# A change to a kernel

A Trainium2 kernel in raw Bass. Each change is traced through the code before it is run; then its result is given, and at the end why.

## The inputs

From the reference program:

~~~python
kernel_name = 'mk_conv_attn_hybrid_d2_conv_nchw256_r2_608108'
~~~

The reference program's inputs, by name, type and shape:

~~~text
x: float32 [8, 128, 32, 32]
L0_conv_wq: float32 [16, 128]
L0_conv_bq: float32 [16]
L0_conv_wk: float32 [16, 128]
L0_conv_bk: float32 [16]
L0_conv_wv: float32 [128, 128]
L0_conv_bv: float32 [128]
L1_attn_g_in_w: float32 [384, 128]
L1_attn_g_in_b: float32 [384]
L1_attn_g_out_w: float32 [128, 128]
L1_attn_g_out_b: float32 [128]
L1_attn_t_in_w: float32 [384, 128]
L1_attn_t_in_b: float32 [384]
L1_attn_t_out_w: float32 [128, 128]
L1_attn_t_out_b: float32 [128]
L1_attn_fus_w1: float32 [256, 256]
L1_attn_fus_b1: float32 [256]
L1_attn_fus_w2: float32 [128, 256]
L1_attn_fus_b2: float32 [128]
L1_attn_ffn_w1: float32 [256, 128]
L1_attn_ffn_b1: float32 [256]
L1_attn_ffn_w2: float32 [128, 256]
L1_attn_ffn_b2: float32 [128]
L1_attn_gn_g: float32 [128]
L1_attn_gn_b: float32 [128]
L1_attn_fn_g: float32 [128]
L1_attn_fn_b: float32 [128]
L1_ffn_gate_w: float32 [128, 8]
L1_ffn_gate_b: float32 [8]
L1_ffn_w1: float32 [8, 128, 512]
L1_ffn_b1: float32 [8, 512]
L1_ffn_w2: float32 [8, 512, 128]
L1_ffn_b2: float32 [8, 128]
~~~

## The kernel

This version passes the check below. Parts that the changes do not touch are left out, as marked.

~~~python
from contextlib import ExitStack
import numpy as np
import concourse.bass as bass
from concourse import mybir
F32 = mybir.dt.float32
BF16 = mybir.dt.bfloat16
U32 = mybir.dt.uint32
ALU = mybir.AluOpType
ACT = mybir.ActivationFunctionType
AX = mybir.AxisListType
P = 128
B = 8
N = 1024
C = 128
NT = N // P
HT = NT // 2
HN = N // 2
D = 16
HEADS = C // D
QH = 4
# ... lines 21 to 30 left out
KROWS = TERMS * D
KM = KROWS + 3
GROUPS = 2 * NT
TILES = GROUPS * QH
E = 8
# ... lines 36 to 39 left out
ROW = C + 4
# ... lines 41 to 46 left out
NORM_STEPS = HT + 3
# ... lines 48 to 50 left out
HEAD_USES = (
    [("x_tokens", h) for h in range(2)] + [("conv_qk", h) for h in range(2)]
    + [("conv_v", h) for h in range(2)] + [("conv_max", t) for t in range(2 * NT)] + [("conv_guard",)]
# ... lines 54 to 61 stand in the diff
HEAD_TURNS = [(len(HEAD_USES) + 1) // 2, len(HEAD_USES) // 2]
TAIL_USES = (
    [("o_tokens", q, h) for q in range(QUADS) for h in range(2)]
    + [("o_channels", w, h) for w in range(2) for h in range(2)]
    + [("fuse1", m, h) for h in range(2) for m in range(2)] + [("fuse2", h) for h in range(2)]
    + [("x1_channels", h) for h in range(2)]
    + [("ffn1", m, h) for h in range(2) for m in range(2)] + [("ffn2", h) for h in range(2)]
    + [("n2_channels", h) for h in range(2)] + [("logits",), ("ranks",)]
# ... lines 70 to 96 stand in the diff
    for n in range(TILES):
        while has_next and done < TILES and n >= 8 and done < (n - 8) * TILES / 48:
            s.append((ahead, ("max_tile", next_quad, done)))
            done += 1
        s.append((0, ("score_tile", quad, n)))
        if n % QH == QH - 1 and n >= QH:
            s.append((0, ("pv_group", quad, n // QH - 1)))
            if n // QH - 1 == NT - 1:
                s.append((0, ("o_copy", quad, 0)))
    if has_next:
# ... lines 107 to 143 stand in the diff
    x_b = x.rearrange("b c h w -> b c (h w)")
    out_b = out.rearrange("b c h w -> b c (h w)")
    parts_d = nc.dram_tensor("parts_d", [B, 3, 3, C, N], BF16).ap()
# ... lines 147 to 152 stand in the diff
    with ctx:
        def sb(name, shape, dt=F32):
            return ctx.enter_context(nc.sbuf_tensor(name, shape, dt))
        def sem(name):
            return ctx.enter_context(nc.semaphore(name))
        bank = [ctx.enter_context(nc.psum_tensor(f"bank{i}", [P, HN], F32)) for i in range(8)]
# ... lines 159 to 162 left out
        tail_ps = bank[7]
# ... lines 164 to 172 left out
        gT = sb("gT", [P, 3, C])
# ... lines 174 to 194 left out
        t_tok = sb("t_tok", [P, NT, C])
        a_tok = sb("a_tok", [P, NT, C])
        a_cm = sb("a_cm", [P, N])
# ... lines 198 to 226 left out
        t_old = sb("t_old", [P, NT, C])
        a_old = sb("a_old", [P, NT, C])
# ... lines 229 to 232 left out
        x1 = sb("x1", [P, NT, C])
        stats2 = sb("stats2", [P, HT, 6])
        mv2 = sb("mv2", [P, HT, 3])
        rstd2 = sb("rstd2", [P, HT])
        rows = sb("rows", [P, NT, ROW])
# ... lines 238 to 269 left out
        weights_filled = sem("weights_filled")
# ... lines 271 to 277 stand in the diff
        split_out = sem("split_out")
# ... lines 279 to 285 left out
        a_made = sem("a_made")
# ... lines 287 to 303 left out
        tail_full = sem("tail_full")
        tail_free = sem("tail_free")
        hid_made = sem("hid_made")
        bias_added = sem("bias_added")
        norm2_step = sem("norm2_step")
        norm2_rstd = sem("norm2_rstd")
        u_normed = sem("u_normed")
# ... lines 311 to 313 left out
        t2_made = sem("t2_made")
        t2_out = sem("t2_out")
        n2_made = sem("n2_made")
# ... lines 317 to 341 left out
        def after(eng, s, count):
            if not isinstance(count, int) or count > 0:
                eng.wait_ge(s, count)
        def head_fill(pe, b, use):
            k = HEAD_BANK[use]
            after(pe, head_free[k], b * HEAD_TURNS[k] + HEAD_TURN[use])
            return head_ps[k], head_full[k]
        def head_read(eng, b, use):
            k = HEAD_BANK[use]
            after(eng, head_full[k], b * HEAD_TURNS[k] + HEAD_TURN[use] + 1)
            return head_ps[k], head_free[k]
        def head_done(eng, b, *uses):
            for use in uses:
                k = HEAD_BANK[use]
                after(eng, head_free[k], b * HEAD_TURNS[k] + HEAD_TURN[use] + 1)
# ... lines 357 to 363 stand in the diff
            def take(order, i):
                for ahead, (name, *args) in order:
# ... lines 366 to 375 stand in the diff
        NAT = [("cqk", None, 2 * D), ("cv", wv, P)]
# ... lines 377 to 400 left out
        def _(sp):
# ... lines 402 to 425 left out
            for dst, src in loads:
                sp.dma_start(dst, src).then_inc(weights_in, 16)
# ... lines 428 to 431 left out
            for e in range(E * CT // NT):
                sp.dma_start(rows_d[e * NT * P:(e + 1) * NT * P, :].rearrange("(t p) r -> p t r", p=P),
                             rows[:, :, :]).then_inc(scratch_zeroed, 16)
            def load_x(b):
                if not (isinstance(b, int) and b == 0):
# ... lines 437 to 448 stand in the diff
                sp.dma_start(parts_d[b, w].rearrange("s c n -> c s n")[0:rows_], parts[0:rows_, :, :])\
# ... lines 450 to 456 stand in the diff
                      .then_inc(cstacks_in, 16)
                    sp.dma_start(ck_stack[D * r:D * r + D, :], parts_d[b, 0, K_PART[r], D:2 * D, :])\
                      .then_inc(cstacks_in, 16)
            def conv_guard(b):
                head_done(sp, b, ("conv_guard",))
                for s in range(3):
                    dst = cq_stack[KROWS + s:KROWS + s + 1, :].rearrange("a (t p) -> a t p", p=P)
                    sp.dma_start(dst, cneg_rows[s * NT:s * NT + NT, :]).then_inc(cguard_in, 16)
            def local_qkv(b, i):
# ... lines 466 to 469 left out
            def global_stacks(b, quad):
# ... lines 471 to 474 left out
                for r in range(TERMS):
                    for w, st, part in ((1, q_stack[quad], Q_PART[r]), (2, k_stack[quad], K_PART[r])):
                        src = parts_d[b, w, part].rearrange("(h d) n -> d h n", d=D)
                        sp.dma_start(st[D * r:D * r + D, :, :], src[:, quad * QH:(quad + 1) * QH, :])\
                          .then_inc(gstacks_in[quad], 16)
            def guard(b, quad):
                after(sp, max_free, b * 2 * (TILES + 1) + (quad + 1) * (TILES + 1))
# ... lines 482 to 488 stand in the diff
                    after(sp, out_, (b + 1) * HT * 32)
                after(sp, scratch_zeroed, SCRATCH_LOADS * 16)
                win = bass.AP(kv_d, (b * (N + 2 * PAD) + 2 * g * P) * 2 * C,
                              [[2 * C, P], [P * 2 * C, 2], [1, WIN * 2 * C]])
                sp.dma_start(kv_win[:, :, :, :].rearrange("p i w c -> p i (w c)"), win).then_inc(kv_in, 16)
                sp.dma_start(ql_tok[:, :, :],
                             ql_d[b, 2 * g * P:(2 * g + 2) * P, :].rearrange("(i p) c -> p i c", p=P))\
                  .then_inc(kv_in, 16)
            def norm_t2(b, h):
                if h == 1:
# ... lines 499 to 507 stand in the diff
                sp.wait_ge(ext_full, e * 3)
# ... lines 509 to 528 left out
        def _(pool):
# ... lines 530 to 567 left out
            pool.memset(stats[:, 0, 0:1], 0.0).then_inc(consts_made, 1)
# ... lines 569 to 581 stand in the diff
                for i in range(2):
# ... lines 583 to 588 stand in the diff
                        lprod[:, i, :, :].rearrange("p w (h d) -> p w h d", d=LD),
# ... lines 590 to 602 stand in the diff
                after(pool, affine_step, b * 6 + h * 1 + 1)
                pool.tensor_tensor(x1[:, t, :], x1[:, t, :], wide(BC["gn_b"]), ALU.add).then_inc(x1_made, 1)
                after(pool, x1_made, b * 2 + h + 1)
# ... lines 606 to 612 stand in the diff
                after(pool, affine_step, b * 6 + 2 + 2 * h + 1)
# ... lines 614 to 621 stand in the diff
                for i in range(NT):
# ... lines 623 to 630 stand in the diff
                    if i * P % HN == 0:
                        pool.wait_ge(t2_out, B * 16)
                        pool.wait_ge(ey_made[c], nth)
                    pool.indirect_dma_start(t2_d, bass.IndirectOffsetOnAxis(ap=token_e[:, i:i + 1], axis=0),
                                            y_e[:, i, :], None, bounds_check=last_token, oob_is_err=False,
                                            compute_op=ALU.add).then_inc(ey_out, 16)
        @block.tensor
        def _(pe):
            mm = nc.tensor.matmul
# ... lines 640 to 691 left out
            def conv_pv(b, i):
# ... lines 693 to 697 left out
                for j in range(NT):
                    last = mm(ps[:, 0:C + 1], cprob[:, j, (i % HT) * P:(i % HT + 1) * P], cv_tok[:, j, :],
                              start=(j == 0), stop=(j == NT - 1))
                last.then_inc(full, 1)
            def a_channels(b, h):
                ps, full = head_fill(pe, b, ("a_channels", h))
                after(pe, a_made, b * 2 + h + 1)
                for i in range(HT):
                    last = turn(ps[:, i * P:(i + 1) * P], a_tok[:, HT * h + i, :])
                last.then_inc(full, 1)
            def global_qk(b, w, h):
                ps, full = head_fill(pe, b, ("global_qk", w, h))
                head_done(pe, b, ("a_channels", h))
                mm(ps[:, :], gT[:, w, :], a_cm[:, h * HN:(h + 1) * HN], start=True, stop=True).then_inc(full, 1)
            def local_qkv(b, i):
# ... lines 713 to 723 stand in the diff
            def max_tile(b, quad, n):
# ... lines 725 to 730 left out
            def guard(b, quad):
# ... lines 732 to 735 left out
            def score_tile(b, quad, n):
# ... lines 737 to 742 left out
                half, j = g // NT, g % NT
                mm(score_ps[n % 2][:, :], k_stack[quad][0:KM, h, j * P:(j + 1) * P],
                   q_stack[quad][0:KM, h, half * HN:(half + 1) * HN], start=True, stop=True).then_inc(score_full, 1)
            def pv_group(b, quad, g):
                half, j = g // NT, g % NT
                after(pe, exp_made, b * 2 * TILES + quad * TILES + g * QH + QH)
# ... lines 749 to 755 stand in the diff
                last.then_inc(pv_made, 1)
            def o_tokens(b, quad, h):
                tail_fill_at(b, ("o_tokens", quad, h))
                after(pe, o_copied, b * 4 + quad * 2 + h + 1)
                for i in range(HT):
                    last = turn(tail_ps[:, i * P:(i + 1) * P], o_raw[:, quad, h, i * P:(i + 1) * P])
                last.then_inc(tail_full, 1)
            def tail_fill_at(b, use):
                after(pe, tail_free, tail_count(b, use))
            def o_channels(b, w, h):
                tail_fill_at(b, ("o_channels", w, h))
                if w == 1 and h == 0:
                    after(pe, ol_made, (b + 1) * 4)
                for i in range(HT):
                    t = HT * h + i
                    src = og_tok[:, t, :, :, :].rearrange("p q h d -> p (q h d)") if w == 0 else ol_tok[:, t, :]
                    last = turn(tail_ps[:, i * P:(i + 1) * P], src)
                last.then_inc(tail_full, 1)
            def fuse1(b, m, h):
                tail_fill_at(b, ("fuse1", m, h))
                for k, w in enumerate((fgT, flT)):
                    last = mm(tail_ps[:, :], w[:, m * C:(m + 1) * C], y_cm[:, k, h * HN:(h + 1) * HN],
                              start=(k == 0), stop=(k == 1))
                last.then_inc(tail_full, 1)
# ... lines 780 to 808 left out
            def logits(b):
                tail_fill_at(b, ("logits",))
                for i in range(NT):
                    last = mm(tail_ps[:, i * E:(i + 1) * E], y_cm[:, 1, i * P:(i + 1) * P], gate[:, :],
                              start=True, stop=True)
                last.then_inc(tail_full, 1)
            def ranks(b):
# ... lines 816 to 819 left out
                mm(tail_ps[:, NT * E:2 * NT * E], ones[:, :], oh, start=True, stop=True).then_inc(tail_full, 1)
            walk(pe, dict(x_tokens=x_tokens, conv_qk=conv_qk, conv_v=conv_v, conv_max=conv_max,
                          conv_guard=conv_guard, conv_exp=conv_exp, conv_pv=conv_pv, a_channels=a_channels,
                          global_qk=global_qk, local_qkv=local_qkv, global_v=global_v, max_tile=max_tile,
# ... lines 824 to 830 stand in the diff
                    if c != 1:
                        pe.wait_ge(ext_free, e * 3 + c // 2)
                    for i in range(n // P):
                        last = turn(bank[c % 2][:, i * P:(i + 1) * P], rows_e[:, lo // P + i, 0:C])
                    last.then_inc(ext_full, 1)
# ... lines 836 to 849 left out
                for c, (lo, n) in enumerate(XT_CHUNKS):
# ... lines 851 to 854 left out
                    for i in range(n // P):
                        for f in range(FC):
                            last = mm(bank[6 + c % 2][:, i * C:(i + 1) * C], hid_e[f][:, lo + i * P:lo + (i + 1) * P],
# ... lines 858 to 860 left out
            with pe.Fori(0, B) as b:
                for k in range(2):
                    pe.wait_ge(fin_in[k], b * 16 + 16)
                    pe.wait_ge(fin_made[k], b)
                    for i in range(HT):
                        last = turn(bank[k][:, i * P:(i + 1) * P], fin_tok[k][:, i, :])
                    last.then_inc(fin_full[k], 1)
        @block.scalar
        def _(act):
            def to(dst, src, **kw):
                return nc.scalar.activation(dst, src, ACT.Identity if kw else ACT.Copy, **kw)
            act.wait_ge(weights_used, len(NAT) + 5)
# ... lines 873 to 879 stand in the diff
                ps, free = head_read(act, b, use)
# ... lines 881 to 884 left out
                to(split_x[0:rows_, n], ps[0:rows_, :], bias=bias, scale=scale)\
                    .then_inc(free, 1)
            def conv_qk(b, h):
                split_load(b, ("conv_qk", h), 0, h, 2 * D, cols[0:2 * D, COL["conv"]:COL["conv"] + 1], 1.0)
            def global_qk(b, w, h):
# ... lines 890 to 893 left out
            def conv_guard(b):
                ps, free = head_read(act, b, ("conv_guard",))
                after(act, cguard_in, b * 48)
                to(cneg_rows[:, :], ps[:, :].bitcast(BF16)[0:3 * NT, 0:P]).then_inc(free, 1)
            def conv_exp(b, h, j):
                ps, free = head_read(act, b, ("conv_exp", h, j))
# ... lines 900 to 903 left out
                nc.scalar.activation(cprob[:, j, :], ps[:, :], ACT.Exp).then_inc(free, 1)
# ... lines 905 to 911 stand in the diff
                g, h = n // QH, n % QH
                if h == 0 and not (isinstance(b, int) and b == 0 and quad == 0 and g < 2):
                    after(act, pv_made, b * 2 * GROUPS + quad * GROUPS + g - 1)
                nc.scalar.activation(prob[:, g % 2, h, :], score_ps[n % 2][:, :], ACT.Exp).then_inc(exp_made, 1)
            def o_copy(b, quad, h):
                after(act, pv_made, b * 2 * GROUPS + quad * GROUPS + (h + 1) * NT)
# ... lines 918 to 924 stand in the diff
            def tail_wait(b, use):
                after(act, tail_full, tail_count(b, use) + 1)
            def o_channels(b, w, h):
                tail_wait(b, ("o_channels", w, h))
                to(y_cm[:, w, h * HN:(h + 1) * HN], tail_ps[:, :]).then_inc(tail_free, 1)
            def silu(b, use, count, bias):
                tail_wait(b, use)
# ... lines 932 to 934 left out
                to(half_t[:, :], tail_ps[:, :], bias=bias, scale=0.5).then_inc(tail_free, 1)
            def fuse1(b, m, h):
                silu(b, ("fuse1", m, h), 2 * h + m, hcols[:, 1 + m:2 + m])
            def ffn1(b, m, h):
                silu(b, ("ffn1", m, h), 4 + 2 * h + m, hcols[:, 3 + m:4 + m])
            def x1_channels(b, h):
                tail_wait(b, ("x1_channels", h))
                to(y_cm[:, 0, h * HN:(h + 1) * HN], tail_ps[:, :]).then_inc(tail_free, 1)
            def n2_channels(b, h):
                tail_wait(b, ("n2_channels", h))
                to(y_cm[:, 1, h * HN:(h + 1) * HN], tail_ps[:, :]).then_inc(tail_free, 1)
            def ranks(b):
                after(act, route_step, b * ROUTE_STEPS + 2)
# ... lines 948 to 954 stand in the diff
                to(b1_e[:, :], b1c[:, bass.ds(e * FC, FC)]).then_inc(eb1_made, 1)
                for c, (lo, n) in enumerate(XT_CHUNKS):
# ... lines 957 to 975 left out
        def _(dve):
# ... lines 977 to 1037 left out
            def statistics(src, st, mv_, step, n):
                for i in range(HT):
                    v.bn_stats(st[:, i, :], src[:, i, :]).then_inc(step, 1)
                after(dve, step, n + HT)
                v.tensor_tensor(mv_[:, :, 0], st[:, :, 1], st[:, :, 4], ALU.add)
                v.tensor_tensor(mv_[:, :, 2], st[:, :, 1], st[:, :, 4], ALU.subtract)
                v.tensor_tensor(mv_[:, :, 1], st[:, :, 2], st[:, :, 5], ALU.add).then_inc(step, 1)
                after(dve, step, n + HT + 1)
                v.tensor_scalar(mv_[:, :, 0], mv_[:, :, 0], 0.5, None, ALU.mult)
                v.tensor_scalar(mv_[:, :, 1], mv_[:, :, 1], 1.0 / C, EPS, ALU.mult, ALU.add)
                v.tensor_tensor(mv_[:, :, 2], mv_[:, :, 2], mv_[:, :, 2], ALU.mult).then_inc(step, 1)
                after(dve, step, n + HT + 2)
                v.scalar_tensor_tensor(mv_[:, :, 1], mv_[:, :, 2], 0.25, mv_[:, :, 1], ALU.mult, ALU.add)\
                    .then_inc(step, 1)
            def normalise(dst, src, mv_, rstd_):
                for i in range(HT):
# ... lines 1054 to 1067 stand in the diff
                ps, free = head_read(dve, b, ("local_qkv", i))
                if not (isinstance(b, int) and b == 0 and i < 2):
                    after(dve, lqkv_out[i % 2], b * HT * 32 + i // 2 * 32)
                v.tensor_tensor(lqkv[:, i % 2, :], ps[:, 0:3 * C],
# ... lines 1072 to 1084 stand in the diff
                v.tensor_reduce(gmax[:, h, i, j:j + 1], max_ps[max_bank(quad, n)][:, :], AX.X, ALU.max)\
                    .then_inc(max_free, 1)
            def guard(b, quad):
# ... lines 1088 to 1098 left out
            def tail_wait(b, use):
                after(dve, tail_full, tail_count(b, use) + 1)
            def o_tokens(b, quad, h):
                tail_wait(b, ("o_tokens", quad, h))
                ps = tail_ps[:, :].rearrange("p (t h c) -> p t h c", h=QH, c=CG)
                n = b * 4 + quad * 2 + h
                v.reciprocal(grecip[:, :, :], ps[:, :, :, D]).then_inc(grecip_made, 1)
                after(dve, grecip_made, n + 1)
# ... lines 1107 to 1113 stand in the diff
                                lprod[:, :, :, :].rearrange("p i w (h d) -> p (i w h) d", d=LD), AX.X, ALU.add)\
                    .then_inc(local_step, 1)
                after(dve, local_step, n + 1)
                v.tensor_tensor(ls[:, :, :, :], ls[:, :, :, :], lmask[:, 2 * g:2 * g + 2, :, :], ALU.add)\
                    .then_inc(local_step, 1)
                after(dve, local_step, n + 2)
                v.tensor_reduce(lmx[:, :, :], ls[:, :, :, :].rearrange("p i w h -> p i h w"), AX.X, ALU.max)\
                    .then_inc(local_step, 1)
# ... lines 1122 to 1127 stand in the diff
                after(dve, local_step, n + 5)
                v.reciprocal(lsum[:, :, :], lsum[:, :, :]).then_inc(local_step, 1)
# ... lines 1130 to 1135 stand in the diff
                v.tensor_reduce(ol_tok[:, 2 * g:2 * g + 2, :],
                                lprod[:, :, :, :].rearrange("p i w c -> p i c w"), AX.X, ALU.add).then_inc(ol_made, 1)
            def silu(b, use, m, h):
                tail_done(dve, b, use)
                v.scalar_tensor_tensor(hid[:, m, h * HN:(h + 1) * HN], tanh_t[:, :], 1.0, half_t[:, :],
                                       ALU.add, ALU.mult).then_inc(hid_made, 1)
            def fuse1(b, m, h):
                silu(b, ("fuse1", m, h), m, h)
            def ffn1(b, m, h):
                silu(b, ("ffn1", m, h), m, h)
            def residual(b, use, h):
                tail_wait(b, use)
                t = slice(HT * h, HT * h + HT)
                v.tensor_tensor(x1[:, t, :], tail_ps[:, :].rearrange("p (t c) -> p t c", c=C), a_old[:, t, :],
                                ALU.add).then_inc(tail_free, 1)
            def fuse2(b, h):
# ... lines 1152 to 1154 left out
                residual(b, ("fuse2", h), h)
            def ffn2(b, h):
                after(dve, x1_bias, b * 2 + h + 1)
# ... lines 1158 to 1188 stand in the diff
                k = [0]
# ... lines 1190 to 1193 left out
                v.tensor_tensor(lg[:, :, :], tail_ps[:, 0:NT * E].rearrange("p (t e) -> p t e", e=E),
                                gate_bc[:, None, :].to_broadcast([P, NT, E]), ALU.add)\
                    .then_inc(tail_free, 1)
# ... lines 1197 to 1206 left out
            def ranks(b):
# ... lines 1208 to 1218 left out
                tail_wait(b, ("ranks",))
# ... lines 1220 to 1224 left out
                v.tensor_copy(cum[:, 0, :], cum[:, NT, :]).then_inc(tail_free, 1)
                step(v.tensor_tensor(cand[:, :, :], cand[:, :, :], onehot[:, :, :], ALU.mult))
                step(v.tensor_reduce(rank[:, :], cand[:, :, :], AX.X, ALU.add))
                step(v.tensor_scalar(over[:, :], rank[:, :], float(CAP), STEP_UP, ALU.is_gt, ALU.mult))
                step(v.scalar_tensor_tensor(rank[:, :], idx[:, :], float(CAP), rank[:, :], ALU.mult, ALU.add))
# ... lines 1230 to 1238 stand in the diff
                dve.wait_ge(ey_out, e * CT * 16)
# ... lines 1240 to 1243 left out
                for c, (lo, n) in enumerate(XT_CHUNKS):
# ... lines 1245 to 1247 left out
                    v.tensor_tensor(y, bank[6 + c % 2][:, 0:n].rearrange("p (t c) -> p t c", c=C),
                                    b2_e[:, 0:1, :].to_broadcast([P, nt, C]), ALU.add).then_inc(ey_free, 1)
# ... lines 1250 to 1273 left out
def kernel(**inputs):
# ... lines 1275 to 1280 left out
    for name in _INS:
        a = _np.ascontiguousarray(inputs[name])
        arrays[f"in_{name}_dram"] = a
        args.append(nc.dram_tensor(f"in_{name}_dram", a.shape, _mybir.dt.from_np(a.dtype), kind="ExternalInput").ap())
    for i, (shape, dtype) in enumerate(_OUTS):
        dt = _mybir.dt.from_np(_np.dtype(dtype))
        args.append(nc.dram_tensor(f"out_{i}_dram", shape, dt, kind="ExternalOutput").ap())
# ... lines 1288 to 1290 left out
~~~

## The check

Each version is built for the chip and then run in the instruction-level simulator with its race detector on. The run must end, and the outputs must be finite and agree with the reference within bounds. A version can fail by a data race, a semaphore race, a deadlock, NaN or inf, wrong values, a read of memory that it has not written, or a refusal by the build. The simulator fills memory that was never written with NaN and refuses most reads of bytes that still belong to an earlier tile.

## Change 1, to the kernel above

~~~diff
--- before.py
+++ after.py
@@ -54,8 +54,8 @@
     + [u for h in range(2) for u in
        [("conv_exp", h, j) for j in range(NT)] + [("conv_pv", i) for i in range(HT * h, HT * h + HT)]]
     + [("a_channels", h) for h in range(2)]
-    + [("global_qk", w, h) for w in range(2) for h in range(2)]
-    + [("local_qkv", i) for i in range(NT)] + [("global_v", h) for h in range(2)]
+    + [u for w in range(2) for u in
+       [("global_qk", w, h) for h in range(2)] + [("local_qkv", i) for i in range(HT * w, HT * w + HT)]]
 )
 HEAD_BANK = {u: n % 2 for n, u in enumerate(HEAD_USES)}
 HEAD_TURN = {u: n // 2 for n, u in enumerate(HEAD_USES)}
@@ -70,27 +70,38 @@
 )
 TAIL_TURN = {u: n for n, u in enumerate(TAIL_USES)}
 TAIL_TURNS = len(TAIL_USES)
-def head_steps():
-    s = [("load_x",), ("hand_over",), ("x_tokens", 0), ("x_tokens", 1), ("conv_qk", 0), ("conv_qk", 1)]
-    s += [("split", 0), ("conv_stacks",), ("conv_v", 0), ("conv_v", 1)]
-    s += [("conv_max", t) for t in range(2 * NT)] + [("conv_guard",)]
+def head_a_steps():
+    s = [("x_tokens", 0), ("x_tokens", 1), ("conv_qk", 0), ("conv_qk", 1), ("split", 0), ("conv_stacks",)]
+    s += [("conv_v", 0), ("conv_v", 1), 20]
+    return s + [("conv_max", t) for t in range(2 * NT)] + [3, ("conv_guard",)]
+def head_b_steps():
+    s = []
     for h in range(2):
-        s += [("conv_exp", h, j) for j in range(NT)]
+        s += [("conv_exp", h, j) for j in range(NT)] + [1]
         s += [("conv_pv", i) for i in range(HT * h, HT * h + HT)]
-    s += [("norm_t", 0), ("norm_t", 1), ("a_channels", 0), ("a_channels", 1)]
+        s += [("stats_t", h), 2, ("norm_t", h)]
+    s += [("keep",), 3, ("a_channels", 0), ("a_channels", 1), 2]
     for w in range(2):
         s += [("global_qk", w, 0), ("global_qk", w, 1), ("split", 1 + w)]
-    s += [("local_qkv", i) for i in range(NT)]
+        s += [("local_qkv", i) for i in range(HT * w, HT * w + HT)]
     return s
-def tail_steps():
+def local_steps():
+    s = []
+    for g in range(NT // 2):
+        s += [("local_dot", g), 5, ("local_max", g), 1, ("local_sum", g), 5, ("local_out", g)]
+    return s
+def tail_a_steps():
     s = [("o_tokens", q, h) for q in range(QUADS) for h in range(2)]
-    s += [("o_channels", w, h) for w in range(2) for h in range(2)]
-    s += [("fuse1", m, h) for h in range(2) for m in range(2)] + [("fuse2", 0), ("fuse2", 1)]
-    s += [("norm_u", 0), ("norm_u", 1), ("x1_channels", 0), ("x1_channels", 1)]
-    s += [("ffn1", m, h) for h in range(2) for m in range(2)] + [("ffn2", 0), ("ffn2", 1)]
-    s += [("norm_v", 0), ("norm_v", 1), ("norm_t2", 0), ("norm_t2", 1), ("n2_channels", 0), ("n2_channels", 1)]
-    s += [("logits",), ("ranks",), ("route",)]
-    return s
+    return s + [("o_channels", w, h) for w in range(2) for h in range(2)]
+def tail_b_steps():
+    s = [("recall",)]
+    s += [("fuse1", m, h) for h in range(2) for m in range(2)] + [1, ("fuse2", 0), ("fuse2", 1)]
+    s += [("stats_u", 0), 2, ("norm_u", 0), ("stats_u", 1), 2, ("norm_u", 1), 6]
+    s += [("x1_channels", 0), 4, ("x1_channels", 1)]
+    s += [("ffn1", m, h) for h in range(2) for m in range(2)] + [1, ("ffn2", 0), ("ffn2", 1)]
+    s += [("stats_v", 0), 2, ("norm_v", 0), ("stats_v", 1), 2, ("norm_v", 1), 8]
+    s += [("stats_t2", 0), 2, ("norm_t2", 0), 4, ("stats_t2", 1), 2, ("norm_t2", 1), 2]
+    return s + [("n2_channels", 0), ("n2_channels", 1), 2, ("logits",), 4, ("ranks",), 4, ("route",)]
 def quad_steps(quad, next_quad, has_next):
     s, done = [], 0
     ahead = 1 if next_quad == 0 else 0
@@ -107,37 +118,56 @@
         s.append((ahead, ("guard", next_quad)))
     s += [(0, ("pv_group", quad, GROUPS - 1)), (0, ("o_copy", quad, 1))]
     return s
-def merge(main, filler):
+def weave(main, *chains):
+    placed = []
+    for c, (ahead, first, last, chain) in enumerate(chains):
+        steps = sum(not isinstance(x, int) for x in chain)
+        room = max(0.0, last - first - sum(x for x in chain if isinstance(x, int)))
+        at = float(first)
+        for x in chain:
+            if isinstance(x, int):
+                at += x
+            else:
+                placed.append((at, c, (ahead, x)))
+                at += room / steps
+    placed.sort(key=lambda x: x[0])
     out, k = [], 0
     for n, step in enumerate(main):
-        while k < len(filler) and k * len(main) <= n * len(filler):
-            out.append(filler[k])
+        while k < len(placed) and placed[k][0] <= n:
+            out.append(placed[k][2])
             k += 1
         out.append(step)
-    return out + filler[k:]
+    return out + [x for _, _, x in placed[k:]]
+def plain(chain, ahead=0):
+    return [(ahead, x) for x in chain if not isinstance(x, int)]
 def first_steps():
-    s = head_steps() + [("global_stacks", 0), ("global_stacks", 1), ("global_v", 0), ("global_v", 1)]
-    s += [("max_tile", 0, t) for t in range(TILES)] + [("guard", 0)]
-    return [(0, x) for x in s]
-def iteration_steps(has_tail, has_head):
-    tail = [(-1, x) for x in tail_steps()] if has_tail else []
-    head = [(1, x) for x in head_steps()] if has_head else []
-    local = [(0, ("local", g)) for g in range(NT // 2)]
+    s = plain([("load_x",)] + head_a_steps()) + plain([("load_x",)], 1) + plain(head_b_steps())
+    s += plain([("global_stacks", 0), ("global_stacks", 1), ("global_v", 0), ("global_v", 1)])
+    main = plain([("max_tile", 0, t) for t in range(TILES)] + [("guard", 0)])
+    return s + weave(main, (1, 0, TILES, head_a_steps()))
+def iteration_steps(has_tail, has_a, has_b):
     seg0 = quad_steps(0, 1, True)
-    seg1 = quad_steps(1, 0, has_head)
-    filler = tail + head
-    n = tail.index((-1, ("o_channels", 1, 1))) + 1 if has_tail else 0
-    out = merge(seg0, filler[:n] + merge(filler[n:], local))
-    if has_head:
+    seg1 = quad_steps(1, 0, has_b)
+    chains = [(0, 14, len(seg0), local_steps())]
+    if has_tail:
+        chains.append((-1, 0, 10, tail_a_steps()))
+    if has_b:
+        chains.append((1, 0, len(seg0), head_b_steps()))
+    out = plain([("load_x",)], 2) if has_a else []
+    out += weave(seg0, *chains)
+    if has_b:
         out += [(1, ("global_stacks", 0))]
-    out += seg1
-    if has_head:
+    chains = []
+    if has_tail:
+        chains.append((-1, 0, len(seg1), tail_b_steps()))
+    if has_a:
+        chains.append((2, 0, len(seg1), head_a_steps()))
+    out += weave(seg1, *chains)
+    if has_b:
         out += [(1, ("global_stacks", 1)), (1, ("global_v", 0)), (1, ("global_v", 1))]
-    else:
-        out += [(1, ("hand_over",))]
     return out
 def last_steps():
-    return [(0, x) for x in tail_steps()]
+    return plain(tail_a_steps() + tail_b_steps())
 def hybrid_kernel(nc, x, wq, bq, wk, bk, wv, bv, g_in_w, g_in_b, g_out_w, g_out_b, t_in_w, t_in_b, t_out_w,
                   t_out_b, fus_w1, fus_b1, fus_w2, fus_b2, ffn_w1, ffn_b1, ffn_w2, ffn_b2, gn_g, gn_b, fn_g,
                   fn_b, gate_w, gate_b, w1, b1, w2, b2, out):
@@ -147,6 +177,7 @@
     kv_d = nc.dram_tensor("kv_d", [B, N + 2 * PAD, 2 * C], F32)
     kv_a = kv_d.ap()
     ql_d = nc.dram_tensor("ql_d", [B, N, C], F32).ap()
+    kept_d = nc.dram_tensor("kept_d", [B, 2, P, NT, C], F32).ap()
     t2_d = nc.dram_tensor("t2_d", [B * N, C], F32).ap()
     rows_d = nc.dram_tensor("rows_d", [E * CAP, ROW], F32).ap()
     ctx = ExitStack()
@@ -271,7 +302,8 @@
         weights_used = sem("weights_used")
         scratch_zeroed = sem("scratch_zeroed")
         x_in = sem("x_in")
-        handed = sem("handed")
+        kept = sem("kept")
+        recalled = sem("recalled")
         head_full = [sem(f"head_full{k}") for k in range(2)]
         head_free = [sem(f"head_free{k}") for k in range(2)]
         split_step = sem("split_step")
@@ -357,7 +389,10 @@
         def tail_done(eng, b, use):
             after(eng, tail_free, tail_count(b, use) + 1)
         def tail_count(b, use):
-            return b * TAIL_TURNS + TAIL_TURN[use]
+            if use[0] == "global_v":
+                return (0 if isinstance(b, int) and b == 0 else (b - 1) * (TAIL_TURNS + 2) + 2) + use[1]
+            last = isinstance(b, int) and b == B - 1
+            return b * (TAIL_TURNS + 2) + (2 if last else 4) + TAIL_TURN[use]
         def max_bank(quad, n):
             return (quad * (TILES + 1) + n) % 2
         def walk(eng, steps):
@@ -366,10 +401,11 @@
                     if name in steps:
                         steps[name](i + ahead if ahead else i, *args)
             take(first_steps(), 0)
-            take(iteration_steps(False, True), 0)
-            with eng.Fori(1, B - 1) as i:
-                take(iteration_steps(True, True), i)
-            take(iteration_steps(True, False), B - 1)
+            take(iteration_steps(False, True, True), 0)
+            with eng.Fori(1, B - 2) as i:
+                take(iteration_steps(True, True, True), i)
+            take(iteration_steps(True, False, True), B - 2)
+            take(iteration_steps(True, False, False), B - 1)
             take(last_steps(), B - 1)
         BIAS_ROWS = ["conv", "gq", "gk", "go", "to", "fus0", "fus1", "ffn0", "ffn1"]
         COL = {n: i for i, n in enumerate(BIAS_ROWS)}
@@ -437,12 +473,14 @@
                     k = HEAD_BANK["conv_v", 1]
                     after(sp, head_full[k], (b - 1) * HEAD_TURNS[k] + HEAD_TURN["conv_v", 1] + 1)
                 sp.dma_start(x_cm[:, :], x_b[b]).then_inc(x_in, 16)
-            def hand_over(b):
-                if isinstance(b, int) and b == 0:
-                    return
-                after(sp, a_made, b * 2)
-                sp.dma_start(t_old[:, :, :], t_tok[:, :, :]).then_inc(handed, 16)
-                sp.dma_start(a_old[:, :, :], a_tok[:, :, :]).then_inc(handed, 16)
+            def keep(b):
+                after(sp, a_made, (b + 1) * 2)
+                sp.dma_start(kept_d[b, 0], t_tok[:, :, :]).then_inc(kept, 16)
+                sp.dma_start(kept_d[b, 1], a_tok[:, :, :]).then_inc(kept, 16)
+            def recall(b):
+                after(sp, kept, (b + 1) * 32)
+                sp.dma_start(t_old[:, :, :], kept_d[b, 0]).then_inc(recalled, 16)
+                sp.dma_start(a_old[:, :, :], kept_d[b, 1]).then_inc(recalled, 16)
             def split(b, w):
                 rows_ = 2 * D if w == 0 else C
                 after(sp, split_step, b * 9 + 3 * w + 3)
@@ -450,7 +488,7 @@
                   .then_inc(split_out, 16)
             def conv_stacks(b):
                 if not (isinstance(b, int) and b == 0):
-                    head_done(sp, b - 1, ("conv_exp", 1, NT - 2), ("conv_exp", 1, NT - 1))
+                    head_read(sp, b - 1, ("conv_exp", 1, NT - 1))
                 after(sp, split_out, b * 48 + 16)
                 for r in range(TERMS):
                     sp.dma_start(cq_stack[D * r:D * r + D, :], parts_d[b, 0, Q_PART[r], 0:D, :])\
@@ -482,7 +520,7 @@
                 for s in range(3):
                     dst = q_stack[quad][KROWS + s:KROWS + s + 1, :, :].rearrange("a h (t p) -> a (h t) p", p=P)
                     sp.dma_start(dst, gneg_rows[s * QH * NT:(s + 1) * QH * NT, :]).then_inc(guard_in[quad], 16)
-            def local(b, g):
+            def local_dot(b, g):
                 if not (isinstance(b, int) and b == 0 and g == 0):
                     after(sp, lpv_made, b * 4 + g)
                 for out_ in lqkv_out:
@@ -499,9 +537,9 @@
                     after(sp, t2_made, (b + 1) * 2)
                     sp.dma_start(t2_d.rearrange("(b t p) c -> b p t c", t=NT, p=P)[b], x1[:, :, :])\
                         .then_inc(t2_out, 16)
-            walk(sp, dict(load_x=load_x, hand_over=hand_over, split=split, conv_stacks=conv_stacks,
+            walk(sp, dict(load_x=load_x, keep=keep, recall=recall, split=split, conv_stacks=conv_stacks,
                           conv_guard=conv_guard, local_qkv=local_qkv, global_stacks=global_stacks, guard=guard,
-                          local=local, norm_t2=norm_t2))
+                          local_dot=local_dot, norm_t2=norm_t2))
             sp.wait_ge(rows_out, B * NT * 16)
             rows_v = rows_d.rearrange("(e t p) r -> e p t r", t=CT, p=P)
             with sp.Fori(0, E) as e:
@@ -569,13 +607,19 @@
             def rms(b, in_, out_, step_sem, step, made_sem):
                 after(pool, step_sem, step)
                 pool.tensor_tensor(out_, in_, half_pow[:, 0:HT], ALU.pow).then_inc(made_sem, 1)
-            def norm_t(b, h):
+            def stats_t(b, h):
                 rms(b, mv[:, :, 1], rstd[:, :], norm_step, b * 2 * NORM_STEPS + (h + 1) * NORM_STEPS, norm_rstd)
-            def norm2(b, k):
+            def tail_rms(b, k):
                 rms(b, mv2[:, :, 1], rstd2[:, :], norm2_step, b * 6 * NORM_STEPS + (k + 1) * NORM_STEPS, norm2_rstd)
             def wide(i, n=HT):
                 return (bc[:, i, :] if isinstance(i, int) else i)[:, None, :].to_broadcast([P, n, C])
-            def local(b, g):
+            def stats_u(b, h):
+                tail_rms(b, h)
+            def stats_v(b, h):
+                tail_rms(b, 2 + h)
+            def stats_t2(b, h):
+                tail_rms(b, 4 + h)
+            def local_dot(b, g):
                 after(pool, kv_in, b * 128 + 32 * (g + 1))
                 if not (isinstance(b, int) and b == 0 and g == 0):
                     after(pool, ol_made, b * 4 + g)
@@ -583,6 +627,7 @@
                     m = pool.tensor_tensor(lprod[:, i, :, :], ql_tok[:, i, None, :].to_broadcast([P, WIN, C]),
                                            kv_win[:, i, :, 0:C], ALU.mult)
                 m.then_inc(lprod_made, 1)
+            def local_sum(b, g):
                 after(pool, local_step, b * 28 + 7 * g + 7)
                 for i in range(2):
                     m = pool.tensor_tensor(
@@ -590,13 +635,12 @@
                         ls[:, i, :, :, None].to_broadcast([P, WIN, LH, LD]),
                         kv_win[:, i, :, C:2 * C].rearrange("p w (h d) -> p w h d", d=LD), ALU.mult)
                 m.then_inc(lpv_made, 1)
-            def o_channels(b, w, h):
-                if w == 0 and h == 0:
-                    after(pool, handed, (b + 1) * 32)
+            def fuse1(b, m, h):
+                if m == 0 and h == 0:
+                    after(pool, recalled, (b + 1) * 32)
                     pool.tensor_tensor(a_old[:, :, :], a_old[:, :, :], wide(BC["fus_b2"], NT), ALU.add)\
                         .then_inc(bias_added, 1)
             def norm_u(b, h):
-                norm2(b, h)
                 t = slice(HT * h, HT * h + HT)
                 after(pool, u_normed, b * 4 + h + 1)
                 pool.tensor_tensor(x1[:, t, :], x1[:, t, :], wide(BC["gn_g"]), ALU.mult).then_inc(affine_step, 1)
@@ -606,7 +650,6 @@
                 tail_done(pool, b, ("fuse2", 1))
                 pool.tensor_tensor(a_old[:, t, :], x1[:, t, :], wide(BC["ffn_b2"]), ALU.add).then_inc(x1_bias, 1)
             def norm_v(b, h):
-                norm2(b, 2 + h)
                 t = slice(HT * h, HT * h + HT)
                 after(pool, u_normed, b * 4 + 2 + h + 1)
                 pool.tensor_tensor(x1[:, t, :], x1[:, t, :], wide(BC["fn_g"]), ALU.mult).then_inc(affine_step, 1)
@@ -614,8 +657,6 @@
                 pool.tensor_tensor(x1[:, t, :], x1[:, t, :], wide(fnb_bc[:, :]), ALU.add).then_inc(affine_step, 1)
                 after(pool, affine_step, b * 6 + 2 + 2 * h + 2)
                 pool.tensor_tensor(x1[:, t, :], x1[:, t, :], t_old[:, t, :], ALU.add).then_inc(t2_made, 1)
-            def norm_t2(b, h):
-                norm2(b, 4 + h)
             def route(b):
                 pool.wait_ge(scratch_zeroed, SCRATCH_LOADS * 16)
                 after(pool, routed, b + 1)
@@ -623,8 +664,8 @@
                     pool.indirect_dma_start(rows_d, bass.IndirectOffsetOnAxis(ap=slot[:, i:i + 1], axis=0),
                                             rows[:, i, :], None, bounds_check=last_slot, oob_is_err=False)\
                         .then_inc(rows_out, 16)
-            walk(pool, dict(norm_t=norm_t, local=local, o_channels=o_channels, norm_u=norm_u, norm_v=norm_v,
-                            norm_t2=norm_t2, route=route))
+            walk(pool, dict(stats_t=stats_t, local_dot=local_dot, local_sum=local_sum, fuse1=fuse1, stats_u=stats_u,
+                            norm_u=norm_u, stats_v=stats_v, norm_v=norm_v, stats_t2=stats_t2, route=route))
             with pool.Fori(1, E + 1) as nth:
                 for i in range(CT):
                     c = i * P // HN
@@ -713,11 +754,11 @@
                 ps, full = head_fill(pe, b, ("local_qkv", i))
                 mm(ps[:, 0:3 * C], a_cm[:, i * P:(i + 1) * P], lT[:, :], start=True, stop=True).then_inc(full, 1)
             def global_v(b, h):
-                ps, full = head_fill(pe, b, ("global_v", h))
+                tail_fill_at(b, ("global_v", h))
                 for i in range(HT):
-                    last = mm(ps[:, i * C:(i + 1) * C], a_cm[:, (HT * h + i) * P:(HT * h + i + 1) * P], gT[:, 2, :],
-                              start=True, stop=True)
-                last.then_inc(full, 1)
+                    last = mm(tail_ps[:, i * C:(i + 1) * C], a_cm[:, (HT * h + i) * P:(HT * h + i + 1) * P],
+                              gT[:, 2, :], start=True, stop=True)
+                last.then_inc(tail_full, 1)
             def max_fill(b, quad, n):
                 if not (isinstance(b, int) and b == 0 and quad == 0 and n < 2):
                     after(pe, max_free, b * 2 * (TILES + 1) + quad * (TILES + 1) + n - 1)
@@ -749,7 +790,7 @@
                 if j == 0:
                     after(pe, o_copied, b * 4 + quad * 2 + half)
                 if quad == 0 and g == 0:
-                    head_done(pe, b, ("global_v", 0), ("global_v", 1))
+                    tail_done(pe, b, ("global_v", 1))
                 for h in range(QH):
                     last = mm(o_ps[CG * h:CG * (h + 1), :], v_tok[:, j, quad * QH + h, :], prob[:, g % 2, h, :],
                               start=(j == 0), stop=(j == NT - 1))
@@ -824,7 +865,7 @@
                           guard=guard, score_tile=score_tile, pv_group=pv_group, o_tokens=o_tokens,
                           o_channels=o_channels, fuse1=fuse1, fuse2=fuse2, x1_channels=x1_channels, ffn1=ffn1,
                           ffn2=ffn2, n2_channels=n2_channels, logits=logits, ranks=ranks))
-            after(pe, tail_free, B * TAIL_TURNS)
+            after(pe, tail_free, B * (TAIL_TURNS + 2))
             with pe.Fori(0, E) as e:
                 pe.wait_ge(erows_in, e * 16 + 16)
                 for c, (lo, n) in enumerate(XT_CHUNKS):
@@ -873,7 +914,7 @@
             def x_tokens(b, h):
                 ps, free = head_read(act, b, ("x_tokens", h))
                 if h == 0 and not (isinstance(b, int) and b == 0):
-                    after(act, handed, b * 32)
+                    after(act, kept, b * 32)
                 to(t_tok[:, HT * h:HT * h + HT, :], ps[:, :].rearrange("p (t c) -> p t c", c=C))\
                     .then_inc(free, 1)
             def split_load(b, use, w, h, rows_, bias, scale):
@@ -905,7 +946,7 @@
             def a_channels(b, h):
                 ps, free = head_read(act, b, ("a_channels", h))
                 if h == 0 and not (isinstance(b, int) and b == 0):
-                    head_done(act, b - 1, ("global_v", 0), ("global_v", 1))
+                    tail_done(act, b - 1, ("global_v", 1))
                 to(a_cm[:, h * HN:(h + 1) * HN], ps[:, :]).then_inc(free, 1)
             def score_tile(b, quad, n):
                 after(act, score_full, b * 2 * TILES + quad * TILES + n + 1)
@@ -918,7 +959,7 @@
                 if not (isinstance(b, int) and b == 0):
                     tail_done(act, b - 1, ("o_tokens", quad, h))
                 to(o_raw[:, quad, h, :], o_ps[:, :]).then_inc(o_copied, 1)
-            def local(b, g):
+            def local_max(b, g):
                 after(act, local_step, b * 28 + 7 * g + 4)
                 nc.scalar.activation(ls[:, :, :, :], ls[:, :, :, :], ACT.Exp, scale=float(1.0 / np.sqrt(LD)))\
                     .then_inc(lexp_made, 1)
@@ -948,7 +989,7 @@
                 nc.scalar.activation(lge[:, :, :], lg[:, :, :], ACT.Exp).then_inc(lexpert, 1)
             walk(act, dict(x_tokens=x_tokens, conv_qk=conv_qk, conv_guard=conv_guard, conv_exp=conv_exp,
                            a_channels=a_channels, global_qk=global_qk, score_tile=score_tile, o_copy=o_copy,
-                           local=local, o_channels=o_channels, fuse1=fuse1, x1_channels=x1_channels, ffn1=ffn1,
+                           local_max=local_max, o_channels=o_channels, fuse1=fuse1, x1_channels=x1_channels, ffn1=ffn1,
                            n2_channels=n2_channels, ranks=ranks))
             with act.Fori(0, E) as e:
                 act.wait_ge(eh_free, e * FC * 3)
@@ -1054,14 +1095,16 @@
                     last = v.tensor_scalar(dst[:, i, 0:C], src[:, i, :], mv_[:, i, 0:1], rstd_[:, i:i + 1],
                                            ALU.subtract, ALU.mult)
                 return last
-            def norm_t(b, h):
+            def stats_t(b, h):
                 t = slice(HT * h, HT * h + HT)
                 head_done(dve, b, ("conv_pv", HT * h + HT - 2), ("conv_pv", HT * h + HT - 1))
-                if h == 0:
-                    after(dve, handed, b * 32)
                 if h == 1 or not (isinstance(b, int) and b == 0):
                     after(dve, a_made, b * 2 + h)
                 statistics(t_tok[:, t, :], stats, mv, norm_step, b * 2 * NORM_STEPS + h * NORM_STEPS)
+            def norm_t(b, h):
+                t = slice(HT * h, HT * h + HT)
+                if h == 0:
+                    after(dve, kept, b * 32)
                 after(dve, norm_rstd, b * 2 + h + 1)
                 normalise(a_tok[:, t, :], t_tok[:, t, :], mv, rstd).then_inc(a_made, 1)
             def local_qkv(b, i):
@@ -1072,13 +1115,13 @@
                                 bc[:, BC["lq"]:BC["lv"] + 1, :].rearrange("p a c -> p (a c)"), ALU.add)\
                     .then_inc(free, 1)
             def global_v(b, h):
-                ps, free = head_read(dve, b, ("global_v", h))
+                after(dve, tail_full, tail_count(b, ("global_v", h)) + 1)
                 if h == 0:
                     after(dve, pv_made, b * 2 * GROUPS)
                 v.tensor_tensor(v_tok[:, HT * h:HT * h + HT, :, 0:D],
-                                ps[:, :].rearrange("p (t h d) -> p t h d", h=HEADS, d=D),
+                                tail_ps[:, :].rearrange("p (t h d) -> p t h d", h=HEADS, d=D),
                                 bc[:, BC["gv"], :].rearrange("p (h d) -> p h d", d=D)[:, None, :, :]
-                                .to_broadcast([P, HT, HEADS, D]), ALU.add).then_inc(free, 1)
+                                .to_broadcast([P, HT, HEADS, D]), ALU.add).then_inc(tail_free, 1)
             def max_tile(b, quad, n):
                 after(dve, max_full, b * 2 * (TILES + 1) + quad * (TILES + 1) + n + 1)
                 h, i, j = n // (2 * NT), n // 2 % NT, n % 2
@@ -1107,7 +1150,7 @@
                 v.tensor_tensor(og_tok[:, HT * h:HT * h + HT, quad, :, :], ps[:, :, :, 0:D],
                                 grecip[:, :, :, None].to_broadcast([P, HT, QH, D]), ALU.mult)\
                     .then_inc(tail_free, 1)
-            def local(b, g):
+            def local_max(b, g):
                 n = b * 28 + 7 * g
                 after(dve, lprod_made, b * 4 + g + 1)
                 v.tensor_reduce(ls[:, :, :, :].rearrange("p i w h -> p (i w h)"),
@@ -1122,6 +1165,8 @@
                 after(dve, local_step, n + 3)
                 v.tensor_tensor(ls[:, :, :, :], ls[:, :, :, :], lmx[:, :, None, :].to_broadcast([P, 2, WIN, LH]),
                                 ALU.subtract).then_inc(local_step, 1)
+            def local_sum(b, g):
+                n = b * 28 + 7 * g
                 after(dve, lexp_made, b * 4 + g + 1)
                 v.tensor_reduce(lsum[:, :, :], ls[:, :, :, :].rearrange("p i w h -> p i h w"), AX.X, ALU.add)\
                     .then_inc(local_step, 1)
@@ -1130,6 +1175,7 @@
                 after(dve, local_step, n + 6)
                 v.tensor_tensor(ls[:, :, :, :], ls[:, :, :, :], lsum[:, :, None, :].to_broadcast([P, 2, WIN, LH]),
                                 ALU.mult).then_inc(local_step, 1)
+            def local_out(b, g):
                 after(dve, lpv_made, b * 4 + g + 1)
                 if g == 0 and not (isinstance(b, int) and b == 0):
                     after(dve, tail_full, tail_count(b - 1, ("o_channels", 1, 1)) + 1)
@@ -1158,31 +1204,36 @@
                 if h == 0:
                     after(dve, x1_bias, b * 2 + 2)
                 residual(b, ("ffn2", h), h)
-            def norm2(b, k, src, dst):
-                n = b * 6 * NORM_STEPS + k * NORM_STEPS
-                statistics(src, stats2, mv2, norm2_step, n)
+            def tail_statistics(b, k, src):
+                statistics(src, stats2, mv2, norm2_step, b * 6 * NORM_STEPS + k * NORM_STEPS)
+            def tail_normalise(b, k, src, dst):
                 after(dve, norm2_rstd, b * 6 + k + 1)
                 return normalise(dst, src, mv2, rstd2)
-            def norm_u(b, h):
-                t = slice(HT * h, HT * h + HT)
+            def half(h):
+                return slice(HT * h, HT * h + HT)
+            def stats_u(b, h):
                 if not (isinstance(b, int) and b == 0 and h == 0):
                     after(dve, n2_made if h == 0 else u_normed, b * 2 if h == 0 else b * 4 + 1)
                 tail_done(dve, b, ("fuse2", h))
-                norm2(b, h, x1[:, t, :], x1[:, t, :]).then_inc(u_normed, 1)
-            def norm_v(b, h):
-                t = slice(HT * h, HT * h + HT)
+                tail_statistics(b, h, x1[:, half(h), :])
+            def norm_u(b, h):
+                tail_normalise(b, h, x1[:, half(h), :], x1[:, half(h), :]).then_inc(u_normed, 1)
+            def stats_v(b, h):
                 after(dve, u_normed, b * 4 + 2 + h)
                 tail_done(dve, b, ("ffn2", h))
-                norm2(b, 2 + h, x1[:, t, :], x1[:, t, :]).then_inc(u_normed, 1)
+                tail_statistics(b, 2 + h, x1[:, half(h), :])
+            def norm_v(b, h):
+                tail_normalise(b, 2 + h, x1[:, half(h), :], x1[:, half(h), :]).then_inc(u_normed, 1)
+            def stats_t2(b, h):
+                after(dve, u_normed if h == 0 else n2_made, b * 4 + 4 if h == 0 else b * 2 + 1)
+                after(dve, t2_made, b * 2 + h + 1)
+                tail_statistics(b, 4 + h, x1[:, half(h), :])
             def norm_t2(b, h):
-                t = slice(HT * h, HT * h + HT)
-                after(dve, u_normed if h == 0 else n2_made, b * 4 + 4 if h == 0 else b * 2 + 1)
                 if h == 0 and not (isinstance(b, int) and b == 0):
                     after(dve, rows_out, b * NT * 16)
                 if h == 0 and isinstance(b, int) and b == 0:
                     after(dve, scratch_zeroed, SCRATCH_LOADS * 16)
-                after(dve, t2_made, b * 2 + h + 1)
-                norm2(b, 4 + h, x1[:, t, :], rows[:, t, :]).then_inc(n2_made, 1)
+                tail_normalise(b, 4 + h, x1[:, half(h), :], rows[:, half(h), :]).then_inc(n2_made, 1)
             def logits(b):
                 tail_wait(b, ("logits",))
                 n = b * ROUTE_STEPS
@@ -1230,9 +1281,11 @@
                 v.scalar_tensor_tensor(slot[:, :], rank[:, :], -1.0, over[:, :], ALU.add, ALU.add).then_inc(routed, 1)
                 assert k[0] == ROUTE_STEPS, k[0]
             walk(dve, dict(split=split, conv_v=conv_v, conv_max=conv_max, conv_guard=conv_guard, conv_pv=conv_pv,
-                           norm_t=norm_t, local_qkv=local_qkv, global_v=global_v, max_tile=max_tile, guard=guard,
-                           o_tokens=o_tokens, local=local, fuse1=fuse1, ffn1=ffn1, fuse2=fuse2, ffn2=ffn2,
-                           norm_u=norm_u, norm_v=norm_v, norm_t2=norm_t2, logits=logits, ranks=ranks))
+                           stats_t=stats_t, norm_t=norm_t, local_qkv=local_qkv, global_v=global_v,
+                           max_tile=max_tile, guard=guard, o_tokens=o_tokens, local_max=local_max,
+                           local_sum=local_sum, local_out=local_out, fuse1=fuse1, ffn1=ffn1, fuse2=fuse2,
+                           ffn2=ffn2, stats_u=stats_u, norm_u=norm_u, stats_v=stats_v, norm_v=norm_v,
+                           stats_t2=stats_t2, norm_t2=norm_t2, logits=logits, ranks=ranks))
             with dve.Fori(1, E + 1) as nth:
                 e = nth - 1
                 dve.wait_ge(erows_in, e * 16 + 16)
~~~

### Trace

1. Hunks in order.
 - HEAD_USES: `global_v` leaves, and `global_qk`/`local_qkv` interleave by w.
 - The step lists split into head_a/head_b/local/tail_a/tail_b. `weave` replaces `merge`; head_a runs two batches ahead.
 - New DRAM `kept_d`; semaphores `kept` and `recalled` replace `handed`.
 - `tail_count` adds two tail uses per batch; `walk` peels one more trip.
 - SP: `keep`, `recall`, and a new wait in `conv_stacks`.
 - Pool: `stats_*` split from `norm_*`; `local_dot`/`local_sum`; bias add moved to `fuse1`.
 - PE: `global_v` writes `tail_ps`. ACT: waits on `kept` and `tail_done`.
 - DVE: local, norm and statistics functions split; `global_v` reads `tail_ps`.

2. Head banks. Uses: 2+2+2+16+1 = 23, then 24 for exp/pv = 47, a_channels 49, and 12 more = 61. HEAD_TURNS becomes [31, 30]. Does the walk follow that order? head_b emits per w: global_qk w,0; w,1; split; local_qkv 4w..4w+3, exactly the list. Iteration i runs head_b(i+1) in seg0 and head_a(i+2) in seg1; first_steps runs a(0), b(0), a(1). The sequence is a0 b0 a1 b1 a2 and so on, so the turn counts hold.

3. Trips. Fori(1, 6) gives i = 1..5, so a(3)..a(7); iteration 0 gives a(2). Take B-2 = 6 gives b(7) and no a. Take 7 has neither. load_x runs for 0, 1, then i+2 = 2..7. Each batch appears once.

4. Tail counts, T = TAIL_TURNS. global_v(0): 0, 1. global_v(1), end of iteration 0: (1-1)*(T+2)+2 = 2, 3. tail(0), iteration 1: starts 4, ends T+3. global_v(2): T+4, T+5. tail(1): T+2+4 = T+6. For i = 6: tail(5) ends at 6(T+2)+1, and global_v(7) is 6(T+2)+2, +3. tail(6) starts 6(T+2)+4 and ends at 7(T+2)+1. tail(7) has no global_v before it: the `last` branch gives 7(T+2)+2, and its b is the int B-1. The total is 8(T+2), equal to `after(pe, tail_free, B * (TAIL_TURNS + 2))`. For i = 1 the register form gives (b-1) = 0 for tail batch 0, and `4 + TAIL_TURN` agrees.

5. Can `tail_free`, incremented by ACT and DVE, be met by the wrong use? Each fill waits for all previous frees of the one bank, so only one use is open. `global_v` frees from DVE and fills through `tail_fill_at`. No ambiguity.

6. `conv_stacks` now waits only for `head_full` of ("conv_exp", 1, NT-1), not the frees. Which readers of cq_stack/ck_stack does that cover? Those are PE matmuls. The Trainium skill's TensorE page states that matmuls start and complete in program order, with the increment on the matmul itself. Use 42 (bank 0, turn 21) being full means use 41 has also read its operands. ACT reads PSUM, not the stack. Closed.

7. `keep(b)`: waits `a_made >= 2(b+1)`, then reads t_tok and a_tok. Overwriters: ACT `x_tokens(b+1,0)` waits `kept >= (b+1)*32`; DVE `norm_t(b+1,0)` waits the same before writing a_tok. x_tokens(i+2) comes in seg1, after keep(i+1) in seg0; in first_steps keep(0) precedes head_a(1). DVE's conv_pv writes to t_tok are behind its own head reads.

8. Two DMAs share `kept`, and the Trainium skill's DMA page warns that later completions can fill an earlier count. Could keep(b+1) meet a wait meant for keep(b)? keep(b+1) needs a_made of b+1, which needs norm_t(b+1,0), which waited `kept >= (b+1)*32`. Batch b has landed entirely before keep(b+1) issues. `recall` waits (b+1)*32, a full multiple, so kept_d[b] has landed.

9. `recall(b)` writes t_old and a_old with no free wait of its own. Last readers: Pool norm_v(b-1) reads t_old; DVE ffn2(b-1) residual reads a_old. SP's own `norm_t2(b-1, 1)` waits `t2_made >= 2b` earlier on its queue, and t2_made follows norm_v on Pool, whose `u_normed` wait follows DVE's ffn2 reads. In-flight recalls cannot mix either, because Pool's wait on `recalled` precedes that t2_made. Closed by `after(sp, t2_made, (b + 1) * 2)`.

10. Readers of recalled data. Pool waits `recalled >= 32(b+1)` in fuse1(0,0), adds the bias and increments `bias_added`. fuse2's DVE wait lines are left out but untouched. norm_v reads t_old later on Pool, whose sequencer already waited. In the list fuse1 precedes fuse2 and norm.

11. a_cm. ACT a_channels(b,0) waits `tail_done(b-1, global_v 1)`. PE issued global_qk(b-1) and local_qkv(b-1) before global_v(b-1), so all reads are finished. global_v(i+1) runs at the end of iteration i, a_channels(i+2) in seg0 of i+1. v_tok is written after `pv_made >= b*2*GROUPS`, all of which lie earlier in the list; pv_group(b,0,0) waits `tail_done` of global_v 1.

12. Local chain. DVE steps are 4 in local_max, then local_sum makes 5, 6 and 7; n is recomputed there, and local_out needs no n. Pool `local_sum` waits +7 before overwriting lprod, read by step 1. local_dot(g) waits `ol_made b*4+g`, so the preceding local_out has read lprod. SP reloads kv_win after `lpv_made`. All four names are in the walks that need them.

13. local_out(i,0) waits for PE's o_channels(i-1,1,1): tail_a is placed at 0..10, local from 14. o_copy(i,0,0) waits o_tokens(i-1,0,0), also placed before 10, while the first o_copy follows score tile 35. Both point backward.

14. Statistics split. Is rstd2/mv2 overwritten early? stats_v(0) waits u_normed 4b+2, stats_v(1) 4b+3, stats_t2(0) 4b+4, stats_t2(1) n2_made 2b+1, next stats_u(0) n2_made 2(b+1). Each waits for the previous normalise. Pool's rms sits between stats and norm in every chain. norm_t2 keeps the `rows_out` and `scratch_zeroed` waits before writing rows. stats_t(h) waits a_made 2b+h, guarding mv and rstd.

15. Deadlock in general: every engine walks one list, `weave` keeps chain order (stable sort on nondecreasing positions), and all new waits name earlier steps: keep after norm_t(1), recall after keep, global_v after ranks. No forward wait appears.

16. PSUM and build. global_v fills 512 fp32 columns of bank 7, one bank; DVE reads one PSUM tensor. kept_d slices [P, NT, C] match t_old/a_old, and DMAs touch SBUF and DRAM only. SBUF does not grow; one semaphore is added. Function `half(h)` collides with no printed DVE name. Expert-phase banks: DVE's last head read, local_qkv(7), precedes its tail(7) frees.

17. Left-out lines: DVE `guard`/`conv_guard` internals, PE `max_tile` waits and `global_stacks` waits. Whether conv_guard and guard share a running count is not printed; conv_guard has moved into the other segment. That is the residual risk.

18. Nothing printed fails. The riskiest new access is recall's overwrite of t_old/a_old, closed by SP's earlier `after(sp, t2_made, (b + 1) * 2)`. The forecast is a pass.

Verdict before the run: it passes the check (chance of passing: 83 in 100).

### Result

The version passed the check.

## Why change 1 passed

A near version deadlocked:

~~~text
DeadlockException: Deadlock detected!
simulate(): machine quiescent with 28 timeline(s) still parked — deadlock:
  core 0 I-1034: parked on SemWait { wait: SyncWait { sync_type: semaphore, id: 138, ant_name: Some("kv_in"), wait_mode: sem_ge_imm, wait_value: Some(32), wait_reg: None }, receive_overhead_ns: 35 }
  core 0 I-153: parked on SemWait { wait: SyncWait { sync_type: semaphore, id: 113, ant_name: Some("head_free1"), wait_mode: sem_ge_imm, wait_value: Some(27), wait_reg: None }, receive_overhead_ns: 0 }
[cut]
~~~

From that version to this one:

~~~diff
--- before.py
+++ after.py
@@ -55,6 +55,6 @@
        [("conv_exp", h, j) for j in range(NT)] + [("conv_pv", i) for i in range(HT * h, HT * h + HT)]]
     + [("a_channels", h) for h in range(2)]
-    + [("global_qk", w, h) for w in range(2) for h in range(2)]
-    + [("local_qkv", i) for i in range(NT)]
+    + [u for w in range(2) for u in
+       [("global_qk", w, h) for h in range(2)] + [("local_qkv", i) for i in range(HT * w, HT * w + HT)]]
 )
 HEAD_BANK = {u: n % 2 for n, u in enumerate(HEAD_USES)}
~~~

The easiest place to break was the order of the head uses. `HEAD_BANK` and `HEAD_TURN` are taken from a use's place in `HEAD_USES`, and `head_fill` waits for every earlier use of that bank to be freed. The engines follow `head_b_steps`, which now runs two `global_qk`, then four `local_qkv`, for each `w`. The list must name the same order. The line that keeps it is `[("global_qk", w, h) for h in range(2)] + [("local_qkv", i) for i in range(HT * w, HT * w + HT)]]`. This rule comes from the code.

The near version listed all four `global_qk` first, at places 49 to 52, and `local_qkv` 0 at place 53, bank 1, turn 26. For batch 0, PE reaches that step after only 25 frees of bank 1 (odd places 1 to 49). It needs 26. The missing one belongs to `("global_qk", 1, 0)`, place 51, which PE issues later, so the cycle is certain.

The message fits. `head_free1` at 27 is the value of `head_done` for place 53, likely the SP `local_qkv` step, whose lines are left out. `kv_in` at 32 is likely Pool's `local_dot(0, 0)`, starved because SP never loads the window. In this version the same step has place 51, turn 25, and its 25 earlier frees all come first.

The trace in hindsight. The forecast was right. Step 2 decided it: it recounted 61 uses, turns of 31 and 30, and matched the list with the order of the steps. Step 15's claim about deadlock leans on step 2, because a fill is ordered by list place. Step 6 rests on the left-out `conv_exp` fill, and step 5 partly on the left-out start of `ranks`. The pass settles the doubt of step 17 about `guard`, `conv_guard`, `max_tile` and `global_stacks` for the simulator only. A chip run was not run.

To carry over. When steps are reordered and bank turns come from the position in a separate list of uses, compare that list with the walked order use by use, and count the frees available at the first fill that moved.
